# A change to a kernel

A Trainium2 kernel in raw Bass. Each change is traced through the code before it is run; then its result is given, and at the end why.

## The inputs

From the reference program:

~~~python
kernel_name = 'mk_dlrm_tower_d1_rec_r8_39e909'
~~~

The reference program's inputs, by name, type and shape:

~~~text
r_gnn_feature: float32 [1024, 128]
ids: int32 [1024, 33]
tbl_0: float32 [125000, 128]
tbl_1: float32 [1250, 128]
tbl_2: float32 [1000, 128]
tbl_3: float32 [1250, 128]
tbl_4: float32 [12500, 128]
tbl_5: float32 [1250, 128]
tbl_6: float32 [12500, 128]
tbl_7: float32 [12500, 128]
tbl_8: float32 [1250, 128]
tbl_9: float32 [1250, 128]
tbl_10: float32 [1250, 128]
tbl_11: float32 [12500, 128]
tbl_12: float32 [12500, 128]
tbl_13: float32 [12500, 128]
tbl_14: float32 [1250, 128]
tbl_15: float32 [12500, 128]
tbl_16: float32 [12500, 128]
tbl_17: float32 [1000, 128]
tbl_18: float32 [1250, 128]
tbl_19: float32 [1250, 128]
tbl_20: float32 [1250, 128]
tbl_21: float32 [1000, 128]
tbl_22: float32 [1000, 128]
tbl_23: float32 [1000, 128]
tbl_24: float32 [1250, 128]
tbl_25: float32 [1250, 128]
tbl_26: float32 [1000, 128]
tbl_27: float32 [1000, 128]
tbl_28: float32 [1250, 128]
tbl_29: float32 [1000, 128]
tbl_30: float32 [1250, 128]
tbl_31: float32 [1000, 128]
tbl_32: float32 [1000, 128]
W_top1: float32 [384, 512]
b_top1: float32 [512]
W_top2: float32 [512, 256]
b_top2: float32 [256]
W_top3: float32 [256, 1]
L0_rec_attn_W: float32 [128, 128]
L0_rec_attn_b: float32 [128]
~~~

## The kernel

This version passes the check below. Lines that stand in the diff are not repeated here, as marked.

~~~python
import concourse.bass as bass
from concourse import mybir
from contextlib import ExitStack
FP32 = mybir.dt.float32
FP32R = mybir.dt.float32r
I32 = mybir.dt.int32
ALU = mybir.AluOpType
ACT = mybir.ActivationFunctionType
AX = mybir.AxisListType
def afm_tower(nc, gnn, ids, tables, w1, b1, w2, b2, w3, attn_w, attn_b, out):
    P = 128
    B, D = gnn.shape
    F = len(tables)
    T = B // P
    K = (F - 1) // 2
    FX = F + K
    PAIRS = K * F
    HALF = PAIRS // 2
    GROUPS = 4
    STEPS = P // GROUPS
    ALL = T * STEPS
    COLS = GROUPS * PAIRS
    CHUNKS = 5
    SLOTS = CHUNKS
    WIDE, THIN = 424, 416
    EDGES = ([0, 424, 848, 1272, 1696, 2112], [0, 416, 840, 1264, 1688, 2112])
    assert EDGES[0][-1] == EDGES[1][-1] == COLS and ALL % 2 == 0
    H1, H2 = w1.shape[1], w2.shape[1]
    M1, M2 = H1 // P, H2 // P
    FU = 8
    XJ = -(-F // FU)
    I = F - 1
# ... lines 33 to 48 stand in the diff
        if s in FIELDS_AT and t > 0:
            jobs.append(("fields", t - 1, FIELDS_AT.index(s)))
        if s in XT_AT and t + 1 < T:
            jobs.append(("x_t", t + 1, XT_AT.index(s)))
        if s in MLP_AT and t > 0:
            jobs.append(("mlp", t - 1, MLP_AT.index(s)))
        return jobs
    units = [("x_t", 0, c) for c in range(XJ)]
    for S in range(ALL):
        pair, odd = divmod(S, 2)
        units += [("hidden", pair, j) for j in ((3, 4) if odd else (0, 1, 2))] + jobs_of(S)
    units += [("fields", T - 1, c) for c in range(FJ)] + [("mlp", T - 1, n) for n in range(3)]
    place = {u: n for n, u in enumerate(units)}
    ctx = ExitStack()
    with ctx:
        def sb(name, shape, dt=FP32):
            return ctx.enter_context(nc.sbuf_tensor(name, shape, dt))
        def pb(name, shape):
            return ctx.enter_context(nc.psum_tensor(name, shape, FP32))
        def sem(name):
            return ctx.enter_context(nc.semaphore(name))
        ids_all = sb("ids_all", [P, T, F], I32)
# ... lines 71 to 86 stand in the diff
        b1_sb = sb("b1_sb", [P, M1])
# ... lines 88 to 110 stand in the diff
        x_dram = nc.dram_tensor("x_dram", (B, F, D), FP32, kind="Internal").ap()
# ... lines 112 to 118 stand in the diff
        s_const = sem("constants_made")
# ... lines 120 to 129 stand in the diff
        s_max = sem("max_ready")
        s_exp = sem("exp_ready")
# ... lines 132 to 140 stand in the diff
        s_mlp_out = sem("mlp_evacuated")
        s_xt_out = sem("x_t_evacuated")
        s_weighted = sem("weighted_ready")
        s_pooled = sem("pooled_summed")
        s_pooled100 = sem("pooled_scaled")
        s_out = sem("out_stored")
        def slot(unit):
            return ring[place[unit] % RING]
        def taken_out(unit):
            kind, a, b = unit
            if kind == "hidden":
                return s_fm, SLOTS * a + b + 1
            if kind == "fields":
                return s_weighted, FJ * a + b + 1
            if kind == "mlp":
                return s_mlp_out, 3 * a + b + 1
            return s_xt_out, XJ * a + b + 1
        def fields_in(c):
# ... lines 159 to 164 stand in the diff
            return slot(("hidden", pair, j)), h
        block = ctx.enter_context(nc.Block())
        @block.sync
        def _(sp):
            def load_fields(t, c, dst, signal):
                for q in range(QS):
                    first = t * P + QS * FN * c + q
                    rows = x_dram[first:first + QS * (FN - 1) + 1:QS, 1:F, :]
                    sp.dma_start(dst[q * I:(q + 1) * I], rows.rearrange("n f d -> f n d")).then_inc(signal, 16)
# ... lines 174 to 181 stand in the diff
                sp.dma_start(x_dram[t * P:(t + 1) * P, :, :], x_rows[:]).then_inc(s_store, 16)
            sp.dma_start(ids_all[:], ids.rearrange("(t p) f -> p t f", p=P)).then_inc(s_ids, 16)
            sp.dma_start(attn_w_rows, attn_w).then_inc(s_small, 16)
            sp.dma_start(gnn_rows, gnn.rearrange("(t p) a -> p t a", p=P)).then_inc(s_small, 16)
            sp.dma_start(attn_b_sb[:], attn_b.rearrange("(a n) -> a n", n=1), allow_slow_non_contiguous=True).then_inc(s_small, 16)
            sp.dma_start(w1_sb[:], w1[0:2 * P, :].rearrange("(k p) n -> p k n", p=P)).then_inc(s_weights, 16)
            sp.dma_start(h1[:].rearrange("p m b -> p (m b)"), w1[2 * P:3 * P, :]).then_inc(s_weights, 16)
            sp.dma_start(w2_sb[:], w2.rearrange("(k p) n -> p k n", p=P)).then_inc(s_weights, 16)
            sp.dma_start(w3_sb[:], w3.rearrange("(k p) n -> p (k n)", p=P), allow_slow_non_contiguous=True).then_inc(s_weights, 16)
# ... lines 191 to 243 stand in the diff
                act.wait_ge(s_hidden, 2 * (SLOTS * pair + j + 1))
                S = 2 * pair
                if j == 0 and S >= FM_BUFS:
                    act.wait_ge(s_red, (S - FM_BUFS) // 2 + 1)
                if j == 2 and S + 1 >= FM_BUFS:
                    act.wait_ge(s_red, (S + 1 - FM_BUFS) // 2 + 1)
                n = THIN if j == 2 else WIDE
                at = [(S + c // CHUNKS) % FM_BUFS * COLS + EDGES[c // CHUNKS][c % CHUNKS] for c in (2 * j, 2 * j + 1)]
                first = fm[:, 0, 0:1]
                dst = bass.AP(tensor=first.tensor, offset=first.offset + at[0],
                              ap=[first.ap[0], [at[1] - at[0], 2], [1, n]])
                nc.scalar.activation(dst, slot(("hidden", pair, j))[:, :, 0:n], ACT.Relu,
# ... lines 256 to 265 stand in the diff
                dst = bass.AP(tensor=first.tensor, offset=first.offset,
                              ap=[first.ap[0], [K // 2, 2], [1, K // 2], [FX + 1, F]])
                nc.scalar.activation(dst, scores_v.rearrange("b h (k i) -> b h k i", i=F), ACT.Exp,
                                     bias=neg_max[:, 0:1], accum_out=exp_sum[:, 0:1]).then_inc(s_exp, 1)
            def scale_attn(t):
# ... lines 271 to 276 stand in the diff
                act.wait_ge(s_xt_out, XJ * t + c + 1)
                x = xt[:, t % 2]
                nc.scalar.copy(x[:, :, F + FU * c:F + FU * c + FU], x[:, :, FU * c:FU * c + FU]).then_inc(s_repeat, 1)
            def evacuate_xt(t, c):
                act.wait_ge(s_xt_done, XJ * t + c + 1)
                if t > 1:
                    act.wait_ge(s_weighted, FJ * (t - 1))
                n = fields_in(c)
                h = -(-n // 4)
                src = slot(("x_t", t, c))[:, 0:h, 0:min(n, 4) * P].rearrange("p h (f b) -> p (h f) b", b=P)
                dst = xt[:, t % 2, :, FU * c:FU * c + n].rearrange("d b f -> d f b")
                nc.scalar.copy(dst, src).then_inc(s_xt_out, 1)
            def evacuate_mlp(t, n):
                act.wait_ge(s_mlp_done, 3 * t + n + 1)
                src = slot(("mlp", t, n))
                if n < 2:
                    m, b, h = ((M1, b1_sb, h1), (M2, b2_sb, h2))[n]
                    for i in range(m - 1):
                        nc.scalar.activation(h[:, i, :], src[:, 0, i * P:(i + 1) * P], ACT.Relu, bias=b[:, i:i + 1])
                    nc.scalar.activation(h[:, m - 1, :], src[:, 0, (m - 1) * P:m * P], ACT.Relu, bias=b[:, m - 1:m])\
                        .then_inc(s_mlp_out, 1)
                    return
                if t > 0:
                    act.wait_ge(s_out, 16 * t)
                nc.scalar.copy(y_row[:], src[0:1, 0, 0:P]).then_inc(s_mlp_out, 1)
                act.wait_ge(s_mlp_out, 3 * t + 3)
                act.dma_start(out[t * P:(t + 1) * P, :].rearrange("b n -> n b"), y_row[:]).then_inc(s_out, 16)
            act.wait_ge(s_small, 48)
# ... lines 305 to 316 stand in the diff
                if s == EXP_AT and t > 0:
                    exps(t - 1)
                if S + 2 < ALL:
                    round_inner(S + 2)
                if s == SCALE_AT and t > 0:
                    scale_attn(t - 1)
                relu(S // 2, 3 if S % 2 else 1)
                if S % 2:
                    relu(S // 2, 4)
                for kind, of, c in jobs_of(S):
                    if kind == "x_t":
                        evacuate_xt(of, c)
                    if kind == "mlp":
                        evacuate_mlp(of, c)
                if t + 1 < T and s - 1 in XT_AT[0:K // FU]:
                    repeat(t + 1, XT_AT.index(s - 1))
# ... lines 333 to 355 stand in the diff
                a = x[:, :, 0:F]
                part, sample, field = a.ap
                a = bass.AP(tensor=a.tensor, offset=a.offset, ap=[part, sample, [0, K], field])
                b = x[:, :, 1:1 + F]
                b = bass.AP(tensor=b.tensor, offset=b.offset, ap=[part, sample, [1, K], field])
# ... lines 361 to 372 stand in the diff
                high = gnn_blocks[:, :, 32:32 + 33 * (STEPS // 2 - 1) + 1:33]
                nc.vector.tensor_scalar(low, g[:, :, 0:STEPS // 2], 1.0, None, ALU.mult)
                src = bass.AP(tensor=g.tensor, offset=g[:, :, STEPS - 1:STEPS].offset,
                              ap=[g.ap[0], g.ap[1], [-g.ap[2][0], STEPS // 2]])
                nc.vector.tensor_scalar(high, src, 1.0, None, ALU.mult).then_inc(s_blocks, 1)
            def row_max(t):
                dve.wait_ge(s_red, STEPS // 2 * (t + 1))
                nc.vector.tensor_reduce(neg_max[:, 0:1], scores_v, AX.XY, ALU.max, negate=True).then_inc(s_max, 1)
            def invert_sum(t):
                dve.wait_ge(s_exp, t + 1)
                nc.vector.reciprocal(inv_sum[:, 0:1], exp_sum[:, 0:1]).then_inc(s_inv, 1)
            def turn_attn(t):
                dve.wait_ge(s_attn, t + 1)
                pairs = exp_pairs[:].rearrange("b (i c) -> b i c", c=FX)
                far = attn[:, 0:K, K:I]
                nc.vector.scalar_tensor_tensor(far, pairs[:, K + 1:F, F:FX].rearrange("b j i -> b i j"), inv_sum[:, 0:1],
                                               far, ALU.mult, ALU.add).then_inc(s_inv, 1)
                dve.wait_ge(s_inv, 3 * t + 2)
                nc.vector.transpose(attn_turned[:].rearrange("p n i -> p i n"), attn[:]).then_inc(s_inv, 1)
            def weigh(t, c):
                dve.wait_ge(s_fields_done, FJ * t + c + 1)
                if c > 0:
                    dve.wait_ge(s_pooled, FJ * t + c)
                own = slice(QS * FN * c, QS * FN * (c + 1))
                y = slot(("fields", t, c))[:].rearrange("d h c -> d (h c)").rearrange("d (b f) -> d b f", f=I)
                nc.vector.tensor_tensor(weighted, y, xt[:, t % 2, own, 0:I], ALU.mult).then_inc(s_weighted, 1)
            def sum_weighted(t, c):
                own = slice(QS * FN * c, QS * FN * (c + 1))
                dve.wait_ge(s_weighted, FJ * t + c + 1)
                if c == 0 and t > 0:
                    dve.wait_ge(s_mlp_done, 3 * (t - 1) + 1)
                nc.vector.tensor_reduce(pooled[:, own], weighted, AX.X, ALU.add).then_inc(s_pooled, 1)
                if c == FJ - 1:
                    dve.wait_ge(s_pooled, FJ * (t + 1))
                    nc.vector.tensor_scalar(pooled[:], pooled[:], 100.0, None, ALU.mult).then_inc(s_pooled100, 1)
            nc.vector.memset(gnn_blocks[:], 0.0).then_inc(s_zero, 1)
            nc.vector.memset(exp_pairs[:], 0.0).then_inc(s_zero, 1)
            nc.vector.memset(attn_t[:], 0.0).then_inc(s_zero, 1)
            dve.wait_ge(s_setup_t, 1)
            nc.vector.tensor_copy(gnn_t[:].rearrange("a (h b) -> a h b", h=2), ring[0][:]).then_inc(s_setup, 1)
# ... lines 413 to 419 stand in the diff
                .then_inc(s_setup, 1)
            gnn_block(0)
            dve.wait_ge(s_xt_out, XJ)
# ... lines 423 to 433 stand in the diff
                    weigh(of, c)
                if s == TURN_AT and t > 0:
                    turn_attn(t - 1)
                if S + 3 < ALL:
                    if (S + 3) % STEPS == 0:
                        dve.wait_ge(s_xt_out, XJ * (t + 2))
                        dve.wait_ge(s_repeat, K // FU * (t + 2))
                    product(S + 3)
                for _, of, c in weighs:
                    sum_weighted(of, c)
                if s == MAX_AT and t > 0:
                    row_max(t - 1)
                    gnn_block(t)
                if s == INV_AT and t > 0:
                    invert_sum(t - 1)
            row_max(T - 1)
# ... lines 450 to 465 stand in the diff
        @block.tensor
        def _(pe):
            def claim(unit):
                n = place[unit] - RING
                if n >= 0:
                    pe.wait_ge(*taken_out(units[n]))
            def hidden(S):
                pe.wait_ge(s_inner, S + 1)
                for c in range(CHUNKS):
                    begin, end = EDGES[S % 2][c:c + 2]
                    bank, h = chunk_place(S, c)
                    dst = bank[:, h, 0:end - begin]
                    if h == 0:
                        claim(("hidden", S // 2, (CHUNKS * (S % 2) + c) // 2))
                    if c < NATIVE[S]:
                        nc.tensor.matmul(dst, attn_wt[:], inner[:, S % INNER_BUFS, begin:end], start=True, stop=True)\
# ... lines 482 to 493 stand in the diff
                return gnn_blocks[:, j, at - s:at - s + STEPS]
            def reduce_steps(S0, last_pair=False):
                t, s0 = divmod(S0, STEPS)
                if s0 == 0:
                    if t > 0:
                        pe.wait_ge(s_exp, t)
                    pe.wait_ge(s_blocks, t + 1)
                pe.wait_ge(s_fm, SLOTS * (S0 // 2) + (3 if last_pair else SLOTS))
                for S in (S0, S0 + 1):
                    if last_pair and S > S0:
                        pe.wait_ge(s_fm, SLOTS * (S0 // 2 + 1))
                    s = S % STEPS
                    for h in range(2):
                        for j in range(GROUPS):
                            at = j * PAIRS + h * HALF
                            last = nc.tensor.matmul(scores[I * j:I * j + I, h, 0:HALF], block_of(s, j),
                                                    fm[:, S % FM_BUFS, at:at + HALF], start=s == 0, stop=s == STEPS - 1,
                                                    skip_group_check=True)
                last.then_inc(s_red, 1)
            def transpose_x(t, c):
                pe.wait_ge(s_gather[c], 16 * fields_in(c) * (t + 1))
                claim(("x_t", t, c))
                to = slot(("x_t", t, c))
                for n in range(fields_in(c)):
                    last = nc.tensor.transpose(to[:, n // 4, n % 4 * P:(n % 4 + 1) * P], x_rows[:, FU * c + n, :], ident[:])
                last.then_inc(s_xt_done, 1)
# ... lines 520 to 535 stand in the diff
                last.then_inc(s_fields_done, 1)
            def mlp(t, n):
                claim(("mlp", t, n))
                bank = slot(("mlp", t, n))
                if n == 0:
                    for m in range(M1):
                        nc.tensor.matmul(bank[:, 0, m * P:(m + 1) * P], w1_sb[:, 0, m * P:(m + 1) * P],
                                         gnn_t[:, t * P:(t + 1) * P], start=m == 0, stop=False, skip_group_check=True)
                    pe.wait_ge(s_pooled100, t + 1)
                    for m in range(M1):
                        last = nc.tensor.matmul(bank[:, 0, m * P:(m + 1) * P], w1_sb[:, 1, m * P:(m + 1) * P],
                                                pooled[:], start=False, stop=True, skip_group_check=True)
                if n == 1:
                    pe.wait_ge(s_mlp_out, 3 * t + 1)
                    for m in range(M2):
                        for k in range(M1):
                            last = nc.tensor.matmul(bank[:, 0, m * P:(m + 1) * P], w2_sb[:, k, m * P:(m + 1) * P], h1[:, k, :],
                                                    start=k == 0, stop=k == M1 - 1)
                if n == 2:
                    pe.wait_ge(s_mlp_out, 3 * t + 2)
                    for k in range(M2):
                        last = nc.tensor.matmul(bank[0:1, 0, 0:P], w3_sb[:, k:k + 1], h2[:, k, :],
                                                start=k == 0, stop=k == M2 - 1)
                last.then_inc(s_mlp_done, 1)
            def keep_clock(n):
                for _ in range(n):
                    nc.tensor.matmul(scores[:, 0, 0:HALF], attn_wt[:], fm[:, 0, 0:HALF], start=True, stop=True)
            pe.wait_ge(s_const, 2)
            pe.wait_ge(s_small, 48)
            for i in range(T):
                last = nc.tensor.transpose(ring[0][:, i // 4, i % 4 * P:(i % 4 + 1) * P], gnn_rows[:, i, :], ident[:])
# ... lines 567 to 572 stand in the diff
            pe.wait_ge(s_zero, 3)
            for S in range(ALL):
                hidden(S)
                for kind, of, c in jobs_of(S):
                    if kind == "fields":
                        fields(of, c)
                    if kind == "x_t":
                        transpose_x(of, c)
                    if kind == "mlp":
                        mlp(of, c)
                if S >= 2 and S % 2 == 0:
                    reduce_steps(S - 2)
            reduce_steps(ALL - 2, True)
            pe.wait_ge(s_exp, T)
            keep_clock(12)
            for c in range(FJ):
                fields(T - 1, c)
            keep_clock(8)
            for n in range(3):
                mlp(T - 1, n)
                if n < 2:
                    keep_clock(3)
def kernel(**inputs):
    import numpy as _np
    import concourse.bacc as _bacc
    from concourse import mybir as _mybir
    from concourse.bass_utils import run_bass_kernel_spmd as _run
    nc = _bacc.Bacc("TRN2", target_bir_lowering=False, num_devices=1)
    arrays = {}
    def given(name):
        a = _np.ascontiguousarray(inputs[name])
        arrays[f"in_{name}"] = a
        return nc.dram_tensor(f"in_{name}", a.shape, _mybir.dt.from_np(a.dtype), kind="ExternalInput").ap()
    fields = inputs["ids"].shape[1]
    args = [given("r_gnn_feature"), given("ids"), [given(f"tbl_{f}") for f in range(fields)]]
    args += [given(n) for n in ("W_top1", "b_top1", "W_top2", "b_top2", "W_top3", "L0_rec_attn_W", "L0_rec_attn_b")]
    out = nc.dram_tensor("out_y", (inputs["ids"].shape[0], 1), FP32, kind="ExternalOutput").ap()
    afm_tower(nc, *args, out)
    r = _run(nc, [arrays], core_ids=[0])
    return r.results[0]["out_y"]
~~~

## The check

Each version is built for the chip and then run in the instruction-level simulator with its race detector on. The run must end, and the outputs must be finite and agree with the reference within bounds. A version can fail by a data race, a semaphore race, a deadlock, NaN or inf, wrong values, a read of memory that it has not written, or a refusal by the build. The simulator fills memory that was never written with NaN and refuses most reads of bytes that still belong to an earlier tile. The race detector takes semaphore waits and drains, with what follows from them, as order. Queue order serves between TensorE's matmuls and transposes, except in the row-tile case below; on another engine it does not order a compute instruction's write after an earlier compute instruction's read, whatever the distance. It also counts as data races, when nothing orders them, two engines on one PSUM bank and 32-partition quadrant, reads included; two matmuls from different row tiles of one tiling mode into one bank and quadrant; and two Pool instructions in which different Q7 cores both read or both write the same 16 partitions, the cores being counted from each operand's start partition. A wait on an engine's compute instruction covers its earlier compute instructions. Most reads of SBUF or PSUM bytes last written under another tensor's name are refused, padding included.

## Change 1, to the kernel above

~~~diff
--- before.py
+++ after.py
@@ -33,16 +33,23 @@
     QS = P // I
     FJ = 4
     FN = STEPS // FJ
-    NATIVE_2 = (2, 5, 8, 11, 14, 17)
-    NATIVE = [2 if S % STEPS in NATIVE_2 else 1 for S in range(ALL)]
-    NATIVE[0], NATIVE[1] = 4, 3
-    SPLIT = COLS - THIN
+    NATIVE_1 = (2, 5, 8, 9, 11, 12, 14, 15, 17, 18)
+    NATIVE = [1 if S % STEPS in NATIVE_1 else 0 for S in range(ALL)]
+    FIRST = 2
+    for S in range(FIRST):
+        NATIVE[S] = CHUNKS
+    LAST = CHUNKS - 1
     INNER_BUFS, HI_BUFS, LO_BUFS, FM_BUFS = 3, 3, 2, 3
+    DMA_BUFS = 3
     RING = 3
     FIELDS_AT = (7, 10, 13, 16)
     XT_AT = (18, 20, 22, 24, 26)
     MLP_AT = (19, 21, 23)
-    MAX_AT, EXP_AT, INV_AT, SCALE_AT, TURN_AT = 1, 2, 2, 3, 4
+    MAX_AT, EXP_AT, INV_AT, SCALE_AT, TURN_AT, SPREAD_AT = 1, 2, 2, 3, 4, 5
+    STORE_AT = 18
+    def gathers_of(S):
+        t, s = divmod(S + 5, STEPS)
+        return t + 1, [f for f in range(F) if f * 2 // 3 == s] if t + 1 < T else []
     def jobs_of(S):
         t, s = divmod(S, STEPS)
         jobs = []
@@ -71,16 +78,17 @@
         x_rows = sb("x_rows", [P, F, D])
         xt = sb("xt", [D, 2, P, FX])
         inner = sb("inner", [D, INNER_BUFS, COLS])
-        inner_hi = sb("inner_hi", [D, HI_BUFS, SPLIT], FP32R)
-        inner_lo = sb("inner_lo", [D, LO_BUFS, SPLIT], FP32R)
+        inner_hi = sb("inner_hi", [D, HI_BUFS, COLS], FP32R)
+        inner_lo = sb("inner_lo", [D, LO_BUFS, EDGES[0][LAST]], FP32R)
+        inner_lo_dma = sb("inner_lo_dma", [D, DMA_BUFS, WIDE], FP32R)
         fm = sb("fm", [P, FM_BUFS, COLS])
         GB = 34 * (STEPS // 2 - 1) + 34
         gnn_blocks = sb("gnn_blocks", [P, GROUPS, GB])
-        x_fields = sb("x_fields", [P, 2, FN, D])
+        x_fields = sb("x_fields", [P, FN, D])
         exp_pairs = sb("exp_pairs", [P, F * FX])
         attn = sb("attn", [P, I, I])
         attn_turned = sb("attn_turned", [P, STEPS, I])
-        attn_t = sb("attn_t", [P, 2, QS, FN, I])
+        attn_t = sb("attn_t", [P, QS, FN, I])
         w1_sb = sb("w1_sb", [P, 2, H1])
         w2_sb = sb("w2_sb", [P, M1, H2])
         w3_sb = sb("w3_sb", [P, M2])
@@ -88,23 +96,26 @@
         b2_sb = sb("b2_sb", [P, M2])
         attn_wt = sb("attn_wt", [D, P])
         attn_wt_hi = sb("attn_wt_hi", [D, P], FP32R)
-        attn_wt_lo = sb("attn_wt_lo", [D, P], FP32R)
+        attn_wt_hi_neg = sb("attn_wt_hi_neg", [D, P], FP32R)
+        attn_wt_lo_neg = sb("attn_wt_lo_neg", [D, P], FP32R)
         attn_b_sb = sb("attn_b_sb", [P, 1])
         gnn_t = sb("gnn_t", [P, B])
         pooled = sb("pooled", [D, P])
-        h1 = sb("h1", [P, M1, P])
-        h2 = sb("h2", [P, M2, P])
-        y_row = sb("y_row", [1, P])
         ident = sb("ident", [P, P])
         neg_max = sb("neg_max", [P, 1])
         exp_sum = sb("exp_sum", [P, 1])
         inv_sum = sb("inv_sum", [P, 1])
-        gnn_rows = x_fields[:, 0, 0:T, :]
-        attn_w_rows = x_fields[:, 1, 0, :]
-        weighted = attn[:].rearrange("p a b -> p (a b)").rearrange("p (b f) -> p b f", f=I)
-        TAIL_INNER = (ALL - 3) % INNER_BUFS
-        attn_t_tail = inner[:, TAIL_INNER, 0:2 * QS * FN * I].rearrange("p (c q n i) -> p c q n i", c=2, q=QS, n=FN)
-        x_fields_tail = x_rows[:, 0:2 * FN, :].rearrange("p (c n) d -> p c n d", c=2)
+        gnn_rows = x_fields[:, 0:T, :]
+        attn_w_rows = attn_turned[:, 0:D // I, :].rearrange("p n i -> p (n i)")
+        spare = attn[:].rearrange("p a b -> p (a b)")
+        weighted = spare.rearrange("p (b f) -> p b f", f=I)
+        h1 = spare[:, 0:H1].rearrange("p (m b) -> p m b", b=P)
+        h2 = spare[:, H1:H1 + H2].rearrange("p (m b) -> p m b", b=P)
+        y_row = spare[0:1, H1 + H2:H1 + H2 + P]
+        assert {S % INNER_BUFS for S in (ALL - 3, ALL - 2)} == {1, 2}
+        attn_t_tail = inner[:, 1:3, :].rearrange("p r n -> p (r n)")[:, 0:FJ * QS * FN * I]\
+            .rearrange("p (c q n i) -> p c q n i", c=FJ, q=QS, n=FN)
+        x_fields_tail = x_rows[:, 0:FJ * FN, :].rearrange("p (c n) d -> p c n d", c=FJ)
         ring = [pb(f"ring{i}", [P, 2, 512]) for i in range(RING)]
         scores = pb("scores", [P, 2, 512])
         scores_v = scores[:, :, 0:HALF]
@@ -112,7 +123,7 @@
         s_ids = sem("ids_loaded")
         s_gather = [sem(f"rows_gathered{c}") for c in range(XJ)]
         s_store = sem("rows_stored")
-        s_fields = [sem(f"fields_loaded{i}") for i in range(2)]
+        s_fields = sem("fields_loaded")
         s_fields_tail = sem("tail_fields_loaded")
         s_small = sem("small_inputs_loaded")
         s_weights = sem("mlp_weights_loaded")
@@ -120,10 +131,13 @@
         s_zero = sem("zeros_made")
         s_setup_t = sem("setup_transposed")
         s_setup = sem("setup_copied")
+        s_wt_neg = sem("negative_weights_ready")
         s_blocks = sem("gnn_blocks_written")
         s_inner = sem("inner_ready")
         s_hi = sem("inner_hi_ready")
         s_lo = sem("inner_lo_ready")
+        s_copied = [sem(f"inner_copied{i}") for i in range(DMA_BUFS)]
+        s_added = [sem(f"inner_hi_taken_off{i}") for i in range(DMA_BUFS)]
         s_hidden = sem("hidden_ready")
         s_fm = sem("fm_ready")
         s_red = sem("two_steps_reduced")
@@ -132,9 +146,9 @@
         s_inv = sem("softmax_chain")
         s_repeat = sem("fields_repeated")
         s_attn = sem("attn_scaled")
-        s_spread = [sem(f"attn_t_written{i}") for i in range(2)]
+        s_spread = sem("attn_t_written")
         s_tail_zero = sem("tail_attn_t_zeroed")
-        s_tail_attn = sem("tail_attn_t_written")
+        s_tail_attn = [sem(f"tail_attn_t_written{i}") for i in range(2)]
         s_fields_done = sem("fields_filled")
         s_mlp_done = sem("mlp_filled")
         s_xt_done = sem("x_t_filled")
@@ -159,6 +173,12 @@
             return min(FU, F - FU * c)
         def native_cols(S):
             return EDGES[S % 2][NATIVE[S]]
+        def split_step(S):
+            return S - FIRST + 1
+        def dma_turn(S):
+            return 16 * len(range(S, FIRST - 1, -DMA_BUFS))
+        def dma_cols(S):
+            return EDGES[S % 2][LAST], EDGES[S % 2][LAST + 1]
         def chunk_place(S, c):
             pair, odd = divmod(S, 2)
             j, h = divmod(CHUNKS * odd + c, 2)
@@ -174,8 +194,14 @@
             def spread_attn(c):
                 for q in range(QS):
                     own = slice(q * I, (q + 1) * I)
-                    sp.dma_start(attn_t[own, c % 2, q], attn_turned[own, c * FN:(c + 1) * FN, :])\
-                        .then_inc(s_spread[c % 2], 16)
+                    sp.dma_start(attn_t[own, q], attn_turned[own, c * FN:(c + 1) * FN, :]).then_inc(s_spread, 16)
+            def copy_inner(S):
+                sp.wait_ge(s_inner, S + 1)
+                if S >= FIRST + DMA_BUFS:
+                    sp.wait_ge(s_hidden, CHUNKS * (S - DMA_BUFS + 1))
+                begin, end = dma_cols(S)
+                sp.dma_start(inner_lo_dma[:, S % DMA_BUFS, 0:end - begin].bitcast(FP32),
+                             inner[:, S % INNER_BUFS, begin:end]).then_inc(s_copied[S % DMA_BUFS], 16)
             def store_rows(t):
                 for c in range(XJ):
                     sp.wait_ge(s_gather[c], 16 * fields_in(c) * (t + 1))
@@ -191,53 +217,68 @@
             sp.dma_start(b1_sb[:], b1.rearrange("(m p) -> p m", p=P), allow_slow_non_contiguous=True).then_inc(s_weights, 16)
             sp.dma_start(b2_sb[:], b2.rearrange("(m p) -> p m", p=P), allow_slow_non_contiguous=True).then_inc(s_weights, 16)
             store_rows(0)
-            store_rows(1)
             sp.wait_ge(s_setup_t, 2)
             sp.wait_ge(s_store, 16)
-            load_fields(0, 0, x_fields[:, 0], s_fields[0])
-            load_fields(0, 1, x_fields[:, 1], s_fields[1])
-            for t in range(T - 1):
-                sp.wait_ge(s_inv, 3 * (t + 1))
-                spread_attn(0)
-                spread_attn(1)
-                for c in (2, 3):
-                    sp.wait_ge(s_fields_done, FJ * t + c - 1)
-                    load_fields(t, c, x_fields[:, c % 2], s_fields[c % 2])
-                    spread_attn(c)
-                if t + 2 < T:
-                    store_rows(t + 2)
-                sp.wait_ge(s_store, 16 * (t + 2))
-                for c in (0, 1):
-                    sp.wait_ge(s_fields_done, FJ * t + c + 3)
-                    load_fields(t + 1, c, x_fields[:, c], s_fields[c])
-            sp.wait_ge(s_store, 16 * T)
-            sp.wait_ge(s_xt_done, XJ * T)
-            load_fields(T - 1, 2, x_fields_tail[:, 0], s_fields_tail)
-            load_fields(T - 1, 3, x_fields_tail[:, 1], s_fields_tail)
+            load_fields(0, 0, x_fields[:], s_fields)
+            copy_inner(FIRST)
+            for S in range(ALL):
+                t, s = divmod(S, STEPS)
+                if S + 3 < ALL:
+                    copy_inner(S + 3)
+                if s == STORE_AT and t + 1 < T:
+                    store_rows(t + 1)
+                if s == SPREAD_AT and t > 0:
+                    sp.wait_ge(s_inv, 3 * t)
+                    spread_attn(0)
+                for c in range(FJ):
+                    if s == FIELDS_AT[c] + 1 and t > 0:
+                        sp.wait_ge(s_fields_done, FJ * (t - 1) + c + 1)
+                        if c + 1 < FJ:
+                            spread_attn(c + 1)
+                            load_fields(t - 1, c + 1, x_fields[:], s_fields)
+                        else:
+                            sp.wait_ge(s_store, 16 * (t + 1))
+                            load_fields(t, 0, x_fields[:], s_fields)
+                if t == T - 1 and s == STORE_AT:
+                    for c in range(1, FJ):
+                        load_fields(T - 1, c, x_fields_tail[:, c], s_fields_tail)
             sp.wait_ge(s_out, 16 * T)
         @block.gpsimd
         def _(pool):
-            def gather(t):
-                for c in range(XJ):
-                    if t > 0:
-                        pool.wait_ge(s_xt_done, XJ * (t - 1) + c + 1)
-                        pool.wait_ge(s_store, 16 * t)
-                    for f in range(FU * c, FU * c + fields_in(c)):
-                        nc.gpsimd.indirect_dma_start(
-                            out=x_rows[:, f, :], out_offset=None, in_=tables[f],
-                            in_offset=bass.IndirectOffsetOnAxis(ap=ids_all[:, t, f:f + 1], axis=0),
-                        ).then_inc(s_gather[c], 16)
+            def gather(t, f):
+                c = f // FU
+                if t > 0:
+                    pool.wait_ge(s_xt_done, XJ * (t - 1) + c + 1)
+                    pool.wait_ge(s_store, 16 * t)
+                nc.gpsimd.indirect_dma_start(
+                    out=x_rows[:, f, :], out_offset=None, in_=tables[f],
+                    in_offset=bass.IndirectOffsetOnAxis(ap=ids_all[:, t, f:f + 1], axis=0),
+                ).then_inc(s_gather[c], 16)
+            def take_off_hi(S):
+                pool.wait_ge(s_hi, split_step(S))
+                pool.wait_ge(s_copied[S % DMA_BUFS], dma_turn(S))
+                begin, end = dma_cols(S)
+                nc.gpsimd.dma_start(inner_lo_dma[:, S % DMA_BUFS, 0:end - begin].bitcast(FP32),
+                                    inner_hi[:, S % HI_BUFS, begin:end].bitcast(FP32), accum_op=ALU.add)\
+                    .then_inc(s_added[S % DMA_BUFS], 16)
             nc.gpsimd.memset(ident[:], 1.0).then_inc(s_const, 1)
             pool.wait_ge(s_const, 1)
             nc.gpsimd.affine_select(out=ident[:], in_=ident[:], compare_op=ALU.is_equal, fill=0.0, base=0,
                                     pattern=[[-1, P]], channel_multiplier=1).then_inc(s_const, 1)
             pool.wait_ge(s_const, 2)
             pool.wait_ge(s_ids, 16)
-            for t in range(T):
-                gather(t)
-            pool.wait_ge(s_lo, ALL - 2)
-            pool.wait_ge(s_hidden, CHUNKS * (ALL - 2))
-            nc.gpsimd.memset(inner[:, TAIL_INNER, 0:2 * QS * FN * I], 0.0).then_inc(s_tail_zero, 1)
+            for f in range(F):
+                gather(0, f)
+            for S in range(-5, ALL):
+                if 0 <= S and S + 2 < ALL:
+                    take_off_hi(S + 2)
+                t, some = gathers_of(S)
+                for f in some:
+                    gather(t, f)
+            pool.wait_ge(s_lo, split_step(ALL - 2))
+            pool.wait_ge(s_hidden, CHUNKS * (ALL - 1))
+            nc.gpsimd.memset(inner[:, 1:3, :].rearrange("p r n -> p (r n)")[:, 0:FJ * QS * FN * I], 0.0)\
+                .then_inc(s_tail_zero, 1)
         @block.scalar
         def _(act):
             def relu(pair, j):
@@ -256,10 +297,11 @@
                                      bias=attn_b_sb[:, 0:1]).then_inc(s_fm, 1)
             def round_inner(S):
                 act.wait_ge(s_inner, S + 1)
-                if S >= HI_BUFS:
+                if S >= FIRST + HI_BUFS:
                     act.wait_ge(s_hidden, CHUNKS * (S - HI_BUFS + 1))
                 at = native_cols(S)
-                nc.scalar.copy(inner_hi[:, S % HI_BUFS, 0:COLS - at], inner[:, S % INNER_BUFS, at:]).then_inc(s_hi, 1)
+                nc.scalar.activation(inner_hi[:, S % HI_BUFS, at:], inner[:, S % INNER_BUFS, at:], ACT.Copy, scale=-1.0)\
+                    .then_inc(s_hi, 1)
             def exps(t):
                 act.wait_ge(s_max, t + 1)
                 first = exp_pairs[:, 1:2]
@@ -271,6 +313,7 @@
                 act.wait_ge(s_inv, 3 * t + 1)
                 if t > 0:
                     act.wait_ge(s_pooled, FJ * t)
+                    act.wait_ge(s_out, 16 * t)
                 src = exp_pairs[:].rearrange("b (i c) -> b i c", c=FX)[:, 0:I, 1:F]
                 nc.scalar.activation(attn[:], src, ACT.Copy, scale=inv_sum[:, 0:1]).then_inc(s_attn, 1)
             def repeat(t, c):
@@ -305,12 +348,11 @@
             act.wait_ge(s_weights, 96)
             act.wait_ge(s_setup, 3)
             nc.scalar.copy(attn_wt_hi[:], attn_wt[:]).then_inc(s_setup, 1)
+            nc.scalar.activation(attn_wt_hi_neg[:], attn_wt[:], ACT.Copy, scale=-1.0).then_inc(s_wt_neg, 1)
             for c in range(XJ):
                 evacuate_xt(0, c)
                 if c < K // FU:
                     repeat(0, c)
-            round_inner(0)
-            round_inner(1)
             for S in range(ALL):
                 t, s = divmod(S, STEPS)
                 relu(S // 2, 2 if S % 2 else 0)
@@ -333,23 +375,22 @@
             exps(T - 1)
             scale_attn(T - 1)
             act.wait_ge(s_inv, 3 * T)
-            act.wait_ge(s_fields_done, FJ * (T - 1))
             act.wait_ge(s_tail_zero, 1)
-            for q in range(QS // 2):
-                own = slice(q * I, (q + 1) * I)
-                nc.scalar.copy(attn_t[own, :, q], attn_turned[own, 0:2 * FN, :].rearrange("p (c n) i -> p c n i", c=2))\
-                    .then_inc(s_tail_attn, 1)
-            for q in range(QS // 2):
-                own = slice(q * I, (q + 1) * I)
-                nc.scalar.copy(attn_t_tail[own, :, q], attn_turned[own, 2 * FN:, :].rearrange("p (c n) i -> p c n i", c=2))\
-                    .then_inc(s_tail_attn, 1)
+            for c in (0, 2):
+                for q in range(QS // 2):
+                    own = slice(q * I, (q + 1) * I)
+                    nc.scalar.copy(attn_t_tail[own, c:c + 2, q],
+                                   attn_turned[own, c * FN:(c + 2) * FN, :].rearrange("p (c n) i -> p c n i", c=2))\
+                        .then_inc(s_tail_attn[c // 2], 1)
             for n in range(3):
                 evacuate_mlp(T - 1, n)
         @block.vector
         def _(dve):
             def product(S):
+                if S >= FIRST + INNER_BUFS:
+                    dve.wait_ge(s_lo, split_step(S - INNER_BUFS))
+                    dve.wait_ge(s_copied[S % DMA_BUFS], dma_turn(S - INNER_BUFS))
                 if S >= INNER_BUFS:
-                    dve.wait_ge(s_lo, S - INNER_BUFS + 1)
                     dve.wait_ge(s_hidden, CHUNKS * (S - INNER_BUFS) + NATIVE[S - INNER_BUFS])
                 t, s = divmod(S, STEPS)
                 x = xt[:, t % 2, GROUPS * s:GROUPS * (s + 1), :]
@@ -361,12 +402,12 @@
                 dst = inner[:, S % INNER_BUFS].rearrange("d (g k f) -> d g k f", g=GROUPS, k=K)
                 nc.vector.tensor_tensor(dst, a, b, ALU.mult).then_inc(s_inner, 1)
             def rest_of_inner(S):
-                dve.wait_ge(s_hi, S + 1)
-                if S >= LO_BUFS:
+                dve.wait_ge(s_hi, split_step(S))
+                if S >= FIRST + LO_BUFS:
                     dve.wait_ge(s_hidden, CHUNKS * (S - LO_BUFS + 1))
-                at = native_cols(S)
-                nc.vector.tensor_tensor(inner_lo[:, S % LO_BUFS, 0:COLS - at], inner[:, S % INNER_BUFS, at:],
-                                        inner_hi[:, S % HI_BUFS, 0:COLS - at].bitcast(FP32), ALU.subtract).then_inc(s_lo, 1)
+                at, end = native_cols(S), EDGES[S % 2][LAST]
+                nc.vector.tensor_tensor(inner_lo[:, S % LO_BUFS, at:end], inner[:, S % INNER_BUFS, at:end],
+                                        inner_hi[:, S % HI_BUFS, at:end].bitcast(FP32), ALU.add).then_inc(s_lo, 1)
             def gnn_block(t):
                 g = gnn_t[:, t * P:(t + 1) * P].rearrange("a (s j) -> a j s", j=GROUPS)
                 low = gnn_blocks[:, :, 0:34 * (STEPS // 2 - 1) + 1:34]
@@ -413,7 +454,7 @@
             dve.wait_ge(s_setup_t, 2)
             nc.vector.tensor_copy(attn_wt[:], ring[1][:, 0, 0:P]).then_inc(s_setup, 2)
             dve.wait_ge(s_setup, 4)
-            nc.vector.tensor_tensor(attn_wt_lo[:], attn_wt[:], attn_wt_hi[:].bitcast(FP32), ALU.subtract).then_inc(s_setup, 1)
+            nc.vector.tensor_tensor(attn_wt_lo_neg[:], attn_wt_hi[:].bitcast(FP32), attn_wt[:], ALU.subtract).then_inc(s_setup, 1)
             dve.wait_ge(s_zero, 3)
             dve.wait_ge(s_weights, 96)
             nc.vector.tensor_tensor(w1_sb[:, 0, :], w1_sb[:, 0, :], h1[:].rearrange("p m b -> p (m b)"), ALU.add)\
@@ -423,11 +464,10 @@
             dve.wait_ge(s_repeat, K // FU)
             product(0)
             product(1)
-            rest_of_inner(0)
             product(2)
             for S in range(ALL):
                 t, s = divmod(S, STEPS)
-                if S + 1 < ALL:
+                if FIRST <= S + 1 < ALL:
                     rest_of_inner(S + 1)
                 weighs = [job for job in (jobs_of(S - 1) if S > 0 else []) if job[0] == "fields"]
                 for _, of, c in weighs:
@@ -450,16 +490,13 @@
             invert_sum(T - 1)
             turn_attn(T - 1)
             dve.wait_ge(s_inv, 3 * T)
-            dve.wait_ge(s_fields_done, FJ * (T - 1))
             dve.wait_ge(s_tail_zero, 1)
-            for q in range(QS // 2, QS):
-                own = slice(q * I, (q + 1) * I)
-                nc.vector.tensor_copy(attn_t[own, :, q], attn_turned[own, 0:2 * FN, :].rearrange("p (c n) i -> p c n i", c=2))\
-                    .then_inc(s_tail_attn, 1)
-            for q in range(QS // 2, QS):
-                own = slice(q * I, (q + 1) * I)
-                nc.vector.tensor_copy(attn_t_tail[own, :, q], attn_turned[own, 2 * FN:, :].rearrange("p (c n) i -> p c n i", c=2))\
-                    .then_inc(s_tail_attn, 1)
+            for c in (0, 2):
+                for q in range(QS // 2, QS):
+                    own = slice(q * I, (q + 1) * I)
+                    nc.vector.tensor_copy(attn_t_tail[own, c:c + 2, q],
+                                          attn_turned[own, c * FN:(c + 2) * FN, :].rearrange("p (c n) i -> p c n i", c=2))\
+                        .then_inc(s_tail_attn[c // 2], 1)
             for c in range(FJ):
                 weigh(T - 1, c)
                 sum_weighted(T - 1, c)
@@ -482,12 +519,16 @@
                             .then_inc(s_hidden, 1)
                         continue
                     if c == NATIVE[S]:
-                        pe.wait_ge(s_lo, S + 1)
-                    at = begin - native_cols(S)
-                    hi, lo = inner_hi[:, S % HI_BUFS, at:at + end - begin], inner_lo[:, S % LO_BUFS, at:at + end - begin]
-                    nc.tensor.matmul(dst, attn_wt_lo[:], hi, start=True, stop=False)
+                        pe.wait_ge(s_lo, split_step(S))
+                    hi = inner_hi[:, S % HI_BUFS, begin:end]
+                    if c < LAST:
+                        lo = inner_lo[:, S % LO_BUFS, begin:end]
+                    else:
+                        pe.wait_ge(s_added[S % DMA_BUFS], dma_turn(S))
+                        lo = inner_lo_dma[:, S % DMA_BUFS, 0:end - begin]
+                    nc.tensor.matmul(dst, attn_wt_lo_neg[:], hi, start=True, stop=False)
                     nc.tensor.matmul(dst, attn_wt_hi[:], lo, start=False, stop=False)
-                    nc.tensor.matmul(dst, attn_wt_hi[:], hi, start=False, stop=True).then_inc(s_hidden, 1)
+                    nc.tensor.matmul(dst, attn_wt_hi_neg[:], hi, start=False, stop=True).then_inc(s_hidden, 1)
             def block_of(s, j):
                 k = min(s, STEPS - 1 - s)
                 at = 34 * k if s == k else 33 * k + 32
@@ -520,16 +561,18 @@
             def fields(t, c):
                 claim(("fields", t, c))
                 bank = slot(("fields", t, c))
-                own, x = attn_t[:, c % 2], x_fields[:, c % 2]
+                own, x = attn_t, x_fields
                 if t < T - 1:
-                    pe.wait_ge(s_spread[c % 2], 16 * QS * (FJ // 2 * t + c // 2 + 1))
-                    pe.wait_ge(s_fields[c % 2], 16 * QS * (FJ // 2 * t + c // 2 + 1))
-                elif c < 2:
-                    pe.wait_ge(s_tail_attn, 2 * QS)
-                    pe.wait_ge(s_fields[c], 16 * QS * (FJ // 2 * t + 1))
+                    pe.wait_ge(s_spread, 16 * QS * (FJ * t + c + 1))
+                    pe.wait_ge(s_fields, 16 * QS * (FJ * t + c + 1))
                 else:
-                    own, x = attn_t_tail[:, c % 2], x_fields_tail[:, c % 2]
-                    pe.wait_ge(s_fields_tail, 2 * 16 * QS)
+                    own = attn_t_tail[:, c]
+                    pe.wait_ge(s_tail_attn[c // 2], QS)
+                    if c == 0:
+                        pe.wait_ge(s_fields, 16 * QS * (FJ * t + 1))
+                    else:
+                        x = x_fields_tail[:, c]
+                        pe.wait_ge(s_fields_tail, (FJ - 1) * 16 * QS)
                 for n in range(FN):
                     h, to = divmod(n * QS * I, 512)
                     last = nc.tensor.matmul(bank[:, h, to:to + QS * I], x[:, n, :], own[:, :, n, :], start=True, stop=True)
@@ -567,6 +610,7 @@
             last.then_inc(s_setup_t, 1)
             nc.tensor.transpose(ring[1][:, 0, 0:P], attn_w_rows, ident[:]).then_inc(s_setup_t, 1)
             pe.wait_ge(s_setup, 6)
+            pe.wait_ge(s_wt_neg, 1)
             pe.wait_ge(s_weights, 96)
             for c in range(XJ):
                 transpose_x(0, c)
~~~

### Trace

1. Hunks in order.
- Constants: NATIVE becomes 1 or 0 per step, with steps 0 and 1 fully native; FIRST, LAST, DMA_BUFS, SPREAD_AT, STORE_AT and `gathers_of` are new.
- SBUF: inner_hi grows to COLS; inner_lo covers [0,1696); inner_lo_dma is new; x_fields and attn_t lose a buffer; attn_wt_hi_neg and attn_wt_lo_neg arrive; h1, h2 and y_row become views of attn; attn_w_rows moves to attn_turned; the tail views cover inner slots 1 and 2 and x_rows.
- Semaphores: s_fields and s_spread become single; s_copied, s_added, s_wt_neg and s_tail_attn[2] are new.
- SP: copy_inner, and a per-step loop for stores, spreads and loads.
- Pool: gathers per field, take_off_hi, a wider tail memset.
- ACT: negated rounding, an s_out wait in scale_attn, a new tail.
- DVE: new waits in product, an add in rest_of_inner, a new tail.
- PE: the split product uses negated operands; field waits change.

2. Sizes. COLS = 2112 = 4·K·F gives F = 33, K = 16, I = 32, QS = 4, FN = 8, XJ = 5. gnn_t copied from [P,2,512] gives B = 1024, T = 8, ALL = 256. With H1 = 512 and H2 = 256 (consistent with the w1 add and the ring bank), bytes per partition are: ids 1056, x_rows 16896, xt 50176, inner 25344, inner_hi 25344, inner_lo 13568, inner_lo_dma 5088, fm 25344, gnn_blocks 8704, x_fields 4096, exp_pairs 6468, attn, attn_turned and attn_t 12288, w1 and w2 8192, four weight tiles 2048, gnn_t 4096, pooled and ident 1024, small ones about 50. The sum is about 209.8 KB against about 212,800 bytes. The old version was 1184 bytes larger, so space closes.

3. Arithmetic. hi = -x_hi. lo = x + hi = x - x_hi. The products are (-w_lo)(-x_hi), w_hi(x - x_hi) and (-w_hi)(-x_hi), whose sum is w·x less w_lo·x_lo, as before. `attn_wt_lo_neg` is hi - w = -w_lo. s_setup still reaches 6, and `pe.wait_ge(s_wt_neg, 1)` covers the new tile.

4. Are the last-chunk columns consistent? Even S: 1696..2112, 416 wide; odd S: 1688..2112, 424 wide. copy_inner, take_off_hi and hidden all use the same edges, and the slot is 424 wide. rest_of_inner ends at 1696 or 1688, inside inner_lo. All c < LAST chunks end there too.

5. Copy and accumulate chain, S = 2: SP waits s_inner 3 and copies into slot 2, s_copied[2] = 16. ACT rounds at iteration 0, s_hi = 1. Pool waits split_step(2) = 1 and dma_turn(2) = 16, then accumulates; s_added[2] = 16. PE waits for 16. At S = 5: range(5,1,-3) has two entries, so 32. Could copy_inner(5) overwrite a slot in use? It waits s_hidden 15, which means hidden(2) finished, and that needed s_added[2]. Both the accumulating DMA and the matmul are past. The Trainium skill warns that an accumulate and another write of the same bytes need a completion wait; both sides have one, at the full 16.

6. inner_hi gains a DMA reader. round_inner(S) waits s_hidden 5(S-2) from S = 5, hence hidden(S-3), hence s_added(S-3). Slots 2, 0 and 1 are first used by S = 2, 3, 4. Closed.

7. inner's readers before product(S): native matmuls (5(S-3)+NATIVE), rest_of_inner (s_lo, which waited s_hi), and the SP copy (s_copied). Products 3 and 4 replace steps 0 and 1, which are wholly native and wait s_hidden 5 and 10. Product(5) waits s_lo 1, s_copied[2] 16, s_hidden 11. inner_lo slots wait for hidden(S-2) from S = 4.

8. Operand rules: a cast or accumulate needs the GpSimd queue. The SP copy is FP32 on both sides through bitcast, and the accumulate is issued from Pool, also FP32 to FP32. The float32r matmul then reads bytes a DMA wrote unrounded. The Trainium skill states no rounding rule for that operand; numerically lo is already a small remainder. This remains a risk that the printed lines cannot settle.

9. Deadlock question on SP, tile t > 0. Iteration 5: copy_inner(8) needs product(8), which follows turn_attn on DVE, then s_inv 3t is met and chunk 0 is spread. PE's fields(·,0) at s = 7 follows hidden(7), whose copy was issued at iteration 4. Iteration 8 needs hidden(8), whose copy came at iteration 5, and then fields_done; chunk 1 is sent long before PE's s = 10. Iterations 11, 14 and 17 repeat this. No cycle.

10. Gathers. Field 32 has 64//3 = 21, so it goes out at Pool iteration 16 of its tile, ahead of the store at 18 and transposes 18 to 26. Field 0 of tile u goes at s = 27 of tile u-2 (or S = -5), and needs store u-1 and its transposes, both issued earlier. Tile 1 needs only the setup transposes and store 0.

11. Single-buffered fields. load(0,0), then per t = 1..7 three loads of t-1 and one of t: 29 in all, and the last wait is 64·(28+1). Each load and spread follows fields_done of the chunk before, so no later increments can meet an earlier wait.

12. h1, h2 and y_row inside attn: 512+256+128 = 896 of 1024. The initial DMA into h1 is read by DVE's w1 add; scale_attn(0) waits s_inv 1, a later DVE instruction. weighted fills all of attn; the last sum precedes s_pooled100, which PE needs before s_mlp_done, and ACT writes h1 only after that. Could the next scale_attn overwrite h1, h2 or y_row early? `act.wait_ge(s_out, 16 * t)` puts it after the output DMA, which follows y's copy and PE's reads. weigh(t,0) follows the attn transpose through s_inv, spread (or the tail copies) and fields_done.

13. attn_w_rows: PE transposes it before s_setup_t 2; DVE waits on that long before writing attn_turned. The s_setup_t wait also protects gnn_rows from load(0,0).

14. The s_xt_done wait before the tail x_rows loads is gone. SP reaches them at S = 242 after waiting fields_done(6,3), a PE instruction after the tile-7 transposes, and s_store 128. The wait on the PE instruction covers PE's earlier transposes and the s_store wait covers the store, so both readers are past.

15. Tail inner: 253%3 = 1, 254%3 = 2, 4096 of 4224 elements. Pool waits s_lo for 254 and s_hidden 1275, so rounding, subtraction, native reads and the copy DMA are past. ACT and DVE each add 2 to each s_tail_attn; PE waits 4. Chunk views give [p,q,n,i], matching the `own` index. The s_fields_tail wait is 192 = 3·64.

16. Weighing: every new buffer reuse closes on a named wait, counts agree at first, middle and last trips, and no wait cycle appears. The riskiest access is the accumulating DMA into inner_lo_dma, closed by the s_copied wait before it and `pe.wait_ge(s_added[S % DMA_BUFS], dma_turn(S))` after it. The remaining doubt is a builder's view of the float32r operand. The forecast is a pass.

Verdict before the run: it passes the check (chance of passing: 82 in 100).

### Result

The version passed the check.

## Why change 1 passed

A near version failed with a semaphore race:

~~~text
SemaphoreRace: PE (I-15943) waits for semaphore $136 tail_attn_t_written >= 4, which can be met by Activation (I-5759) (incremented it to 1), DVE (I-7812) (incremented it to 2), Activation (I-5760) (incremented it to 3), DVE (I-7813) (incremented it to 4) and also by DVE (I-7812) (incremented it to 2), DVE (I-7813) (incremented it to 4), DVE (I-7814) (incremented it to 6), DVE (I-7815) (incremented it to 8): on hardware the wait may pass after either.
~~~

From that version to this one:

~~~diff
--- before.py
+++ after.py
@@ -149,5 +149,5 @@
         s_spread = sem("attn_t_written")
         s_tail_zero = sem("tail_attn_t_zeroed")
-        s_tail_attn = sem("tail_attn_t_written")
+        s_tail_attn = [sem(f"tail_attn_t_written{i}") for i in range(2)]
         s_fields_done = sem("fields_filled")
         s_mlp_done = sem("mlp_filled")
@@ -382,5 +382,5 @@
                     nc.scalar.copy(attn_t_tail[own, c:c + 2, q],
                                    attn_turned[own, c * FN:(c + 2) * FN, :].rearrange("p (c n) i -> p c n i", c=2))\
-                        .then_inc(s_tail_attn, 1)
+                        .then_inc(s_tail_attn[c // 2], 1)
             for n in range(3):
                 evacuate_mlp(T - 1, n)
@@ -497,5 +497,5 @@
                     nc.vector.tensor_copy(attn_t_tail[own, c:c + 2, q],
                                           attn_turned[own, c * FN:(c + 2) * FN, :].rearrange("p (c n) i -> p c n i", c=2))\
-                        .then_inc(s_tail_attn, 1)
+                        .then_inc(s_tail_attn[c // 2], 1)
             for c in range(FJ):
                 weigh(T - 1, c)
@@ -568,5 +568,5 @@
                 else:
                     own = attn_t_tail[:, c]
-                    pe.wait_ge(s_tail_attn, QS if c < 2 else 2 * QS)
+                    pe.wait_ge(s_tail_attn[c // 2], QS)
                     if c == 0:
                         pe.wait_ge(s_fields, 16 * QS * (FJ * t + 1))
~~~

The easiest place to break was the tail spread. ACT and DVE each copy half the `q` blocks for `c = 0` and then `c = 2`, and PE wants the first half before the second is finished. With QS = 4, each engine adds 2 per half.

The line that holds is `.then_inc(s_tail_attn[c // 2], 1)`, with `pe.wait_ge(s_tail_attn[c // 2], QS)`. Each semaphore gets exactly 4 increments in all, so a wait for 4 needs every one of them.

The near version kept one semaphore and waited for `QS if c < 2 else 2 * QS`. Its total was 8, and nothing orders ACT's copies against DVE's. The message shows the wait for 4 met by ACT I-5759 and I-5760 with DVE I-7812 and I-7813, or by DVE I-7812 to I-7815 alone. In the second case ACT's two partition groups of `attn_t_tail` may still be unwritten when PE reads them. On a chip that would give wrong sums (not run).

The wait for 8 was safe, being the full total. So was the older kernel's only wait on this semaphore, `pe.wait_ge(s_tail_attn, 2 * QS)`, against 8 increments.

The deciding rule, that a wait may not be meetable by different increments, comes from the message; the counts come from the code.

The trace in hindsight. The deciding count is in step 15: "ACT and DVE each add 2 to each s_tail_attn; PE waits 4". That is right and closes the race, but the step never says that 4 is the semaphore's whole total, nor that one shared semaphore would let DVE's four copies meet it. Step 16 names the accumulating DMA as riskiest instead.

Step 10 is false in "at Pool iteration 16 of its tile". `gathers_of` returns `t + 1`, so field 32 of tile u goes out at iteration 16 of tile u-1. The order before the store at 18 stands.

Recounted and right: the 1184 bytes in step 2, 29 loads in step 11, 4096 of 4224 and 1275 in step 15. The pass settles step 8's doubt for the build and simulator only. Step 2's H1 and H2 are inferred.

To carry over. When two unordered engines increment one semaphore for successive parts of a buffer, check that each wait counts every increment that is ordered neither after the wait nor after the increments it counts; otherwise one engine alone may meet it, and a semaphore per part removes that.
